# A change to a kernel

A Trainium2 kernel in raw Bass for eight cores. Each change is traced through the code before it is run; then its result is given, and at the end why.

## The inputs

From the reference program:

~~~python
kernel_name = 'mk_adaln_d1_jaxref_1024_6d6243'
~~~

The reference program's inputs, by name, type and shape, before any split over the cores:

~~~text
L0_attn_x: float32 [8, 4096, 1024]
L0_attn_k1: float32 [16, 1024]
L0_attn_k2: float32 [16, 1024]
L0_attn_k3: float32 [16, 1024]
L0_attn_a1: float32 [16, 64, 1]
L0_attn_a2: float32 [16, 64, 1]
L0_attn_b1: float32 [16, 64, 1]
L0_attn_b2: float32 [16, 64, 1]
L0_attn_c: float32 [16, 64, 1]
L0_attn_value_weight: float32 [16, 1024, 64]
L0_attn_output_weight: float32 [16, 1024, 64]
L0_ffn_routing_token: float32 [1024]
L0_ffn_light_gamma: float32 [1024]
L0_ffn_light_w1: float32 [1024, 512]
L0_ffn_light_b1: float32 [512]
L0_ffn_light_w2: float32 [512, 1024]
L0_ffn_light_b2: float32 [1024]
L0_ffn_heavy_gamma: float32 [1024]
L0_ffn_heavy_w1: float32 [1024, 4096]
L0_ffn_heavy_b1: float32 [4096]
L0_ffn_heavy_w2: float32 [4096, 1024]
L0_ffn_heavy_b2: float32 [1024]
L0_c: float32 [8, 1024]
L0_wmod: float32 [1024, 6144]
~~~

## The kernel

This version passes the check below. Parts that the changes do not touch are left out, as marked.

~~~python
import numpy as np
from contextlib import ExitStack
import concourse.bass as bass
import concourse.mybir as mybir
from concourse.bass_utils import run_bass_kernel_spmd
F32 = mybir.dt.float32
BF16 = mybir.dt.bfloat16
I32 = mybir.dt.int32
AF = mybir.ActivationFunctionType
ALU = mybir.AluOpType
AX = mybir.AxisListType
IOA = bass.IndirectOffsetOnAxis
B, N, D = 8, 4096, 1024
H = 16
NCH = 32
STR = 1028
NSUP = 1024
NG = NSUP // 128
NITER = 49
NBIS = 46
DH, DL = 4096, 512
BIGF = float(1 << 20)
PIH = 1.5707963267948966
NEARLY = 17
FIX_CHUNKS, FIX_PER = 7, 7
BIS_CHUNKS, BIS_PER = 16, 3
NXS = 8
MASK_CHUNK = FIX_CHUNKS + BIS_CHUNKS
class Count:
    def __init__(self):
        self.n = 0
    def up(self):
        self.n += 1
        return 1
SEMS = (
    "consts_sp", "consts_pool", "cvec", "wm0", "wm1", "wv", "k123", "ow", "rtok",
    "mod_out", "mod_in", "iota", "gb_row", "lb2", "hb2", "lb1", "lg", "hg", "lw1", "lw2",
    "onesq", "onesqb", "hw1", "hw2_0", "hw2_1", "hw2_2", "hw2_3", "scat0", "scat1", "scat2", "goff", "hb1",
    "xg0", "xg1", "y_add", "spill", "y0", "y1",
    "silu", "modmm", "modev", "modrow_a", "modrow_b", "mabs", "modfT", "modf", "modfb", "bc_mm", "bc_ev",
    "sbr_red", "sbr_mm", "sbr_ev", "bias_mm", "bias_ev", "folded", "trig_b", "sinu", "g12", "cosv", "pmm", "pev",
    "arena", "kcol",
    "negm", "stat1", "hbf", "hbf_used", "hTe", "xproj", "vals", "proj_read", "cr", "dx", "pe2x", "p2c", "p2e",
    "cv", "vals_read", "cum", "tot", "carry", "t1", "den_read", "rden", "num", "outbf", "outbf_used", "oTe", "oproj",
    "xm", "negm2", "stat2", "h2b", "stat3", "sred", "st2", "z2w",
    "dve", "act",
    "gb_mm", "gb_ev", "lb2g", "hb2g", "lwf", "es_in", "es", "rt_v", "rt_t", "rt_own", "dve2",
    "l_hbf", "l_tp", "l_hT", "l_w1", "l_gel", "l_tp2", "l_oT", "l_w2", "l_xo", "hw1f", "hw2f", "slots",
    "h_hbf", "h_tp", "h_hT", "h_w1", "h_gel", "h_tp2", "h_oT", "h_w2", "h_ev",
)
def build():
    nc = bass.Bass("TRN2", target_bir_lowering=False)
    T = {}
    S = {}
    with ExitStack() as ctx:
        _declare(nc, ctx, T)
        for name in SEMS:
            S[name] = ctx.enter_context(nc.semaphore(name))
        for k in range(NXS):
            S["x", k] = ctx.enter_context(nc.semaphore(f"x{k}"))
        with nc.Block() as block:
            @block.sync
            def _(e):
                sp_program(e, T, S)
            @block.scalar
            def _(e):
                act_program(e, T, S)
            @block.vector
            def _(e):
                dve_program(e, T, S, nc)
            @block.tensor
            def _(e):
                pe_program(e, T, S)
            @block.gpsimd
            def _(e):
                pool_program(e, T, S)
    return nc
def _declare(nc, ctx, T):
    def d(name, shape, dtype=F32, kind="ExternalInput"):
        T[name] = nc.dram_tensor(name, list(shape), dtype, kind=kind).ap()
    def sb(name, shape, dtype=F32):
        T[name] = ctx.enter_context(nc.sbuf_tensor(name, list(shape), dtype))[:]
    def ps(name, shape, dtype=F32):
        T[name] = ctx.enter_context(nc.psum_tensor(name, list(shape), dtype))[:]
# ... lines 85 to 97 left out
    d("d_goff", [NSUP, 8], I32, kind="Internal")
    ps("pVA", [128, 512]); ps("pVB", [128, 512]); ps("pX", [128, 512])
    ps("pCA", [128, 512]); ps("pCB", [128, 512]); ps("pCR", [128, 512])
    ps("pT", [128, 1024], BF16); ps("pTOT", [128, 512])
    sb("x", [128, NCH * STR])
    sb("WVb", [128, 8 * 1024], BF16)
    sb("OWb", [128, 8 * 1024], BF16)
    sb("K123b", [128, 8 * 48], BF16)
    sb("Ub", [128, 128], BF16)
    sb("idb", [128, 128], BF16)
    sb("ones1b", [1, 128], BF16); sb("ones1f", [1, 128], F32)
    sb("rsb", [4, 3 * 128], BF16); sb("oh3b", [128, 9], BF16)
    sb("biasrow", [1, 1072], BF16)
    sb("CB1b", [128, 1024]); sb("SBb", [128, 1024]); sb("Rb", [128, 1024])
    sb("carry_acc", [4, 512])
    sb("cvt", [128, 1024], BF16)
    sb("sbr_col", [128, 1])
    sb("p1s", [128, 512]); sb("p2s", [128, 512])
    sb("s_sb", [128, NCH]); sb("es", [128, NCH])
    sb("hbf", [128, 1024], BF16); sb("hT", [128, 1024], BF16)
    sb("crbf", [128, 16], BF16)
    sb("carry", [4, 512], BF16)
    sb("big1", [128, 2048])
    sb("outbf", [128, 1024], BF16); sb("outT", [128, 1024], BF16)
    sb("cp1", [128, 16]); sb("cpc", [128, 16]); sb("dxc", [128, 32]); sb("dx", [128, 32])
    sb("p2c", [128, 16]); sb("p2e", [128, 16]); sb("pe2x", [128, 16])
    sb("den", [128, 16]); sb("rden", [128, 16]); sb("dent", [128, 16])
    sb("bst", [128, 8]); sb("bcnt", [128, 1], BF16)
    sb("h2", [128, 1024])
    sb("tA", [128, 1]); sb("tB", [128, 1]); sb("tC", [128, 1]); sb("tD", [128, 1])
    sb("tE", [128, 1]); sb("tG", [128, 1]); sb("tH", [128, 1])
    sb("r0", [1, 8]); sb("kcol", [128, 6])
    x = T["x"]
    base = NEARLY * STR
    def xv(off, nfloat):
        assert off + nfloat <= (NCH - NEARLY) * STR, (off, nfloat)
        return x[:, base + off: base + off + nfloat]
    T["v_g1"] = xv(0, 1024)
    T["v_g2"] = xv(1024, 1024)
    T["v_sv"] = xv(2048, 256)
    T["v_cvv"] = xv(2304, 256)
    T["v_su"] = xv(2560, 128)
    T["v_cu"] = xv(2688, 128)
    T["v_rr"] = xv(2816, 128)
    T["v_ncr"] = xv(2944, 32)
    T["v_wpc"] = (xv(3072, 1024).bitcast(BF16), xv(4096, 1024).bitcast(BF16))
    T["v_GAb"] = xv(5120, 1024)
    T["v_row1"] = xv(6144, 1024)[0:1, :]
    T["v_row2"] = xv(7168, 1024)[0:1, :]
    T["v_stg"] = xv(8192, 128)[0:48, :]
    T["modrow"] = xv(8704, 6144)[0:1, :]
    T["modF"] = xv(14848, 48)
    T["modFb"] = xv(14896, 24).bitcast(BF16)
    T["trigp"] = xv(14920, 40)
    T["tF3"] = T["p2s"][:, 96:128]
    T["slot_i32"] = T["p2s"][:, 384:416].bitcast(I32)
    T["eqb"] = T["p2s"][:, 416:432].bitcast(BF16)
    T["supb"] = T["p2s"][:, 432:448].bitcast(BF16)
    T["rowP"] = T["p2s"][:, 448:480][0:1, :]
    T["rowQ"] = T["p2s"][:, 480:512][0:1, :]
    T["hb2gb"] = T["carry_acc"][:, 0:512].bitcast(BF16)[0:1, :]
    T["tF"] = T["p1s"][:, 416:448]
    T["tF2"] = T["p1s"][:, 448:480]
    T["t1v"] = T["big1"][:, 0:1024]
    T["t2v"] = T["big1"][:, 1024:2048]
    T["z2"] = T["big1"][:, 1024:2048]
    T["z2a"] = T["big1"][:, 0:1024]
    T["hb1bA"] = T["Rb"][:, 0:1024].bitcast(BF16)[0:1, :]
    T["hb1bB"] = T["big1"][:, 0:1024].bitcast(BF16)[0:1, :]
# ... lines 167 to 190 left out
    T["h_tps"] = (T["pT"], T["pTOTb"])
def xrow(T, c):
    return T["x"][:, c * STR: c * STR + 1024]
def pad(T, c, k):
    return T["x"][:, c * STR + 1024 + k: c * STR + 1024 + k + 1]
def heads(ap, n):
    return ap.rearrange("p (h a) -> p h a", h=n)
def per_head(ap, n):
    return ap.unsqueeze(2).to_broadcast([128, n, 64])
def sp_program(e, T, S):
# ... lines 201 to 205 left out
    for c in range(NEARLY):
        if c >= NXS:
            e.wait_ge(S["x", c % NXS], 16 * (c // NXS))
        e.dma_start(xrow(T, c), T["x_in"][c * 128:(c + 1) * 128, :]).then_inc(S["x", c % NXS], 16)
    e.wait_ge(S["modrow_a"], 2)
    e.wait_ge(S["modrow_b"], 2)
# ... lines 212 to 216 left out
    for c in range(NEARLY, NCH):
        if c >= NXS:
            e.wait_ge(S["x", c % NXS], 16 * (c // NXS))
        e.dma_start(xrow(T, c), T["x_in"][c * 128:(c + 1) * 128, :]).then_inc(S["x", c % NXS], 16)
    for c in range(NCH):
        e.wait_ge(S["st2"], c + 1)
        e.dma_start(T["d_x"][c * 128:(c + 1) * 128, :],
                    T["x"][:, c * STR:(c + 1) * STR]).then_inc(S["spill"], 16)
    e.wait_ge(S["sred"], NCH)
    e.dma_start(T["Rb"][0:1, 0:1024], T["d_mod"][0:1, 5120:6144]).then_inc(S["gb_row"], 16)
    e.dma_start(T["h2"][0:1, 0:1024], T["lb2"]).then_inc(S["lb2"], 16)
    e.dma_start(T["dx"][:, 0:8], T["lgF"]).then_inc(S["lg"], 16)
    e.dma_start(T["dx"][:, 8:16], T["hgF"]).then_inc(S["hg"], 16)
    e.dma_start(T["iotaw"], T["c_iotaw"]).then_inc(S["iota"], 16)
    e.wait_ge(S["oproj"], NCH)
# ... lines 232 to 235 left out
        z = T["t1v"] if c % 2 == 0 else T["t2v"]
        e.wait_ge(S["l_xo"], c + 1)
        e.dma_start(T["y"][c * 128:(c + 1) * 128, :], z).then_inc(S["y0" if c % 2 == 0 else "y1"], 16)
    for k, n in enumerate((11, 11, 10)):
        e.wait_ge(S[f"scat{k}"], 16 * n)
    e.dma_start(T["goff"].rearrange("p (g k) -> p g k", g=NG),
                T["d_goff"].rearrange("(g p) k -> p g k", p=128)).then_inc(S["goff"], 16)
    e.wait_ge(S["y0"], 16 * 16)
    e.wait_ge(S["y1"], 16 * 16)
    e.wait_ge(S["spill"], 16 * NCH)
    e.wait_ge(S["y_add"], 16 * NG)
def pool_program(e, T, S):
    e.dma_start(T["idb"], T["c_id"]).then_inc(S["consts_pool"], 16)
    e.dma_start(T["Ub"], T["c_U"]).then_inc(S["consts_pool"], 16)
    e.dma_start(T["ones1b"], T["c_ones1"]).then_inc(S["consts_pool"], 16)
    e.dma_start(T["rsb"], T["c_rs"]).then_inc(S["consts_pool"], 16)
    e.dma_start(T["oh3b"], T["c_oh3"]).then_inc(S["consts_pool"], 16)
    for q in range(3):
        for s8 in range(8):
            k = q * 8 + s8
            if k >= 2:
                e.wait_ge(S["modmm"], k - 1)
            e.dma_start(T["v_wpc"][k % 2],
                        T["wmod"][s8 * 128:(s8 + 1) * 128, q * 2048:(q + 1) * 2048]).then_inc(S[f"wm{k % 2}"], 16)
    e.dma_start(T["WVb"].rearrange("p (s o) -> p s o", s=8),
                T["WV"].rearrange("(s p) o -> p s o", p=128)).then_inc(S["wv"], 16)
    e.dma_start(T["K123b"].rearrange("p (s o) -> p s o", s=8),
                T["K123"].rearrange("(s p) o -> p s o", p=128)).then_inc(S["k123"], 16)
    e.dma_start(T["OWb"].rearrange("p (s o) -> p s o", s=8),
                T["OW"].rearrange("(s p) o -> p s o", p=128)).then_inc(S["ow"], 16)
    bc = e.alloc_register("bc")
    e.reg_mov(bc, NSUP - 1)
    for c in range(NCH):
        e.wait_ge(S["t1"], c + 1)
        e.tensor_tensor(T["t1v"], T["t1v"], T["t2v"], ALU.add).then_inc(S["num"], 1)
        e.wait_ge(S["num"], c + 1)
        e.wait_ge(S["rden"], c + 1)
        if c > 0:
            e.wait_ge(S["outbf_used"], c)
        e.tensor_tensor(heads(T["outbf"], 16), heads(T["t1v"], 16), per_head(T["rden"], 16),
                        ALU.mult).then_inc(S["outbf"], 1)
    e.wait_ge(S["sred"], NCH)
    e.dma_start(T["lb1b"], T["lb1"]).then_inc(S["lb1"], 16)
    e.wait_ge(S["vals"], NCH)
    e.dma_start(T["v_lw1b"].rearrange("p (s o) -> p s o", s=8),
                T["lw1"].rearrange("(s p) o -> p s o", p=128)).then_inc(S["lw1"], 16)
    e.dma_start(T["v_lw2b"].rearrange("p (s o) -> p s o", s=4),
                T["lw2"].rearrange("(s p) o -> p s o", p=128)).then_inc(S["lw2"], 16)
    e.wait_ge(S["oproj"], NCH)
    e.dma_start(T["onesqb"], T["c_ones2"]).then_inc(S["onesqb"], 16)
    e.wait_ge(S["y0"], 16 * 8)
    e.wait_ge(S["y1"], 16 * 8)
    e.wait_ge(S["spill"], 16 * NCH)
    for p in range(4):
        e.dma_start(T["v_hw1b"].rearrange("p (s o) -> p s o", s=8)[:, :, p * 1024:(p + 1) * 1024],
                    T["hw1"].rearrange("(s p) o -> p s o", p=128)[:, :, p * 1024:(p + 1) * 1024]).then_inc(S["hw1"], 16)
    e.wait_ge(S["y0"], 16 * 16)
    e.wait_ge(S["y1"], 16 * 16)
    for p in range(4):
        e.dma_start(T["v_hw2b"][:, p * 8192:(p + 1) * 8192].rearrange("p (s o) -> p s o", s=8),
                    T["hw2"][p * 1024:(p + 1) * 1024, :].rearrange("(s p) o -> p s o", p=128)).then_inc(S[f"hw2_{p}"], 16)
    e.wait_ge(S["iota"], 16)
    e.wait_ge(S["slots"], 1)
    for c in range(NCH):
        if c >= 3:
            e.wait_ge(S[f"scat{c % 3}"], 16 * (c // 3))
        e.indirect_dma_start(T["d_goff"], IOA(T["slot_i32"][:, c:c + 1], 0),
                             T["iotaw"][:, c * 8:(c + 1) * 8], None,
                             bounds_check=bc, oob_is_err=False).then_inc(S[f"scat{c % 3}"], 16)
    e.wait_ge(S["hw2f"], 4)
    e.dma_start(T["hb1bA"], T["hb1"][0:1, 0:2048]).then_inc(S["hb1"], 16)
    e.dma_start(T["hb1bB"], T["hb1"][0:1, 2048:4096]).then_inc(S["hb1"], 16)
    e.wait_ge(S["goff"], 16)
    def gather(g):
        if g >= 2:
            e.wait_ge(S["h_hbf"], g - 1)
        e.indirect_dma_start(T["xg"][g % 2], None, T["d_x"],
                             IOA(T["goff"][:, g * 8: g * 8 + 1], 0)).then_inc(S[f"xg{g % 2}"], 16)
    for g in range(NG):
        gather(g)
        if g > 0:
# ... lines 317 to 319 left out
            e.indirect_dma_start(T["y"], IOA(T["goff"][:, (g - 1) * 8: (g - 1) * 8 + 1], 0),
                                 T["h_f"][(g - 1) % 2], None, compute_op=ALU.add).then_inc(S["y_add"], 16)
    e.wait_ge(S["h_ev"], NG)
    e.wait_ge(S["y_add"], 16 * (NG - 1))
    e.indirect_dma_start(T["y"], IOA(T["goff"][:, (NG - 1) * 8: (NG - 1) * 8 + 1], 0),
                         T["h_f"][(NG - 1) % 2], None, compute_op=ALU.add).then_inc(S["y_add"], 16)
def act_program(e, T, S):
    act = Count()
    mr = T["modrow"]
    row1, row2 = T["v_row1"], T["v_row2"]
    e.wait_ge(S["cvec"], 16)
    e.activation(T["hbf"][:, 0:8], T["h2"][:, 0:8], AF.Silu).then_inc(S["silu"], 1)
    for q in range(3):
        e.wait_ge(S["modmm"], 8 * (q + 1))
# ... lines 334 to 352 left out
            e.copy(T[dst][:, hcol * 512:(hcol + 1) * 512], T["pVB"]).then_inc(S["bc_ev"], 1)
    e.wait_ge(S["sbr_mm"], 1)
    e.copy(T["sbr_col"], T["pVB"][:, 0:1]).then_inc(S["sbr_ev"], 1)
    for grp, (lo, hi) in enumerate(((0, 512), (512, 1024), (1024, 1072))):
        e.wait_ge(S["bias_mm"], grp + 1)
        e.copy(T["biasrow"][:, lo:hi], T["pCB"][0:1, 0:hi - lo]).then_inc(S["bias_ev"], 1)
    tg = T["trigp"]
    e.wait_ge(S["consts_sp"], 64)
    e.wait_ge(S["trig_b"], 1)
    e.wait_ge(S["kcol"], 1)
    n = 0
    for ser in range(2):
        acol = tg[:, 16 * ser: 16 * ser + 8]
        bcol = tg[:, 16 * ser + 8: 16 * ser + 16]
        bpi = T["dx"] if ser == 0 else T["dxc"]
        pdst = T["p1s"] if ser == 0 else T["p2s"]
        for k in range(8):
            if n > 0:
                e.wait_ge(S["g12"], n)
            e.activation(T["v_su"], T["v_rr"], AF.Sin, scale=acol[:, k:k + 1]).then_inc(S["sinu"], 1)
            e.activation(T["v_cu"], T["v_rr"], AF.Sin, bias=T["kcol"][:, 0:1],
                         scale=acol[:, k:k + 1]).then_inc(S["sinu"], 1)
            e.activation(T["v_sv"][:, k * 32:(k + 1) * 32], T["v_ncr"], AF.Sin,
                         bias=bcol[:, k:k + 1], scale=acol[:, k:k + 1])
            e.activation(T["v_cvv"][:, k * 32:(k + 1) * 32], T["v_ncr"], AF.Sin,
                         bias=bpi[:, k:k + 1], scale=acol[:, k:k + 1]).then_inc(S["cosv"], 1)
            n += 1
            for hh in range(2):
                h = 2 * k + hh
                e.wait_ge(S["pmm"], 16 * ser + h + 1)
                e.copy(pdst[:, h * 32:(h + 1) * 32], T["pX"][:, 0:32]).then_inc(S["pev"], 1)
    def second_norm(c):
        e.wait_ge(S["negm2"], c + 1)
        if c > 0:
            e.wait_ge(S["sred"], c)
        e.activation(T["z2a"], xrow(T, c), AF.Square, bias=T["tE"][:, 0:1],
                     accum_out=T["tG"][:, 0:1]).then_inc(S["act"], act.up())
        e.wait_ge(S["act"], act.n)
        e.activation(T["tG"], T["tG"], AF.Ln, scale=T["kcol"][:, 1:2],
                     bias=T["kcol"][:, 2:3]).then_inc(S["act"], act.up())
        e.wait_ge(S["act"], act.n)
        e.activation(T["tG"], T["tG"], AF.Exp, scale=T["kcol"][:, 3:4]).then_inc(S["stat2"], 1)
        e.wait_ge(S["h2b"], c + 1)
        e.activation(T["z2a"], T["h2"], AF.Square, accum_out=T["tH"][:, 0:1]).then_inc(S["act"], act.up())
        e.wait_ge(S["act"], act.n)
        e.activation(T["tH"], T["tH"], AF.Ln, bias=T["kcol"][:, 4:5]).then_inc(S["act"], act.up())
        e.wait_ge(S["act"], act.n)
        e.activation(T["tH"], T["tH"], AF.Exp, scale=T["kcol"][:, 3:4],
                     bias=T["kcol"][:, 5:6]).then_inc(S["stat3"], 1)
    def copy_out(c):
        e.wait_ge(S["outbf_used"], c + 1)
        if c > 0:
            e.wait_ge(S["oproj"], c)
        e.copy(T["outT"], T["pT"]).then_inc(S["oTe"], 1)
    for c in range(NCH):
        e.wait_ge(S["negm"], c + 1)
        if c > 0:
            e.wait_ge(S["hbf_used"], c)
        e.activation(T["hbf"], xrow(T, c), AF.Square, bias=T["tB"][:, 0:1],
                     accum_out=T["tC"][:, 0:1]).then_inc(S["act"], act.up())
        e.wait_ge(S["act"], act.n)
        e.activation(T["tC"], T["tC"], AF.Ln, scale=T["kcol"][:, 1:2],
                     bias=T["kcol"][:, 2:3]).then_inc(S["act"], act.up())
        e.wait_ge(S["act"], act.n)
        e.activation(T["tC"], T["tC"], AF.Exp, scale=T["kcol"][:, 3:4]).then_inc(S["stat1"], 1)
        e.wait_ge(S["hbf_used"], c + 1)
        if c > 0:
            e.wait_ge(S["vals"], c)
        e.copy(T["hT"], T["pT"]).then_inc(S["hTe"], 1)
        if c > 0:
            copy_out(c - 1)
        e.wait_ge(S["proj_read"], c + 1)
        if c > 0:
            e.wait_ge(S["tot"], c)
            e.wait_ge(S["rden"], c)
        e.activation(T["crbf"], T["cpc"], AF.Exp).then_inc(S["cr"], 1)
        e.activation(T["dx"], T["dxc"], AF.Exp).then_inc(S["dx"], 1)
        e.wait_ge(S["p2c"], c + 1)
        e.activation(T["p2e"], T["p2c"], AF.Exp).then_inc(S["p2e"], 1)
        if c > 0:
            second_norm(c - 1)
    copy_out(NCH - 1)
    second_norm(NCH - 1)
    for hcol in range(2):
        e.wait_ge(S["gb_mm"], hcol + 1)
        e.copy(T["GBb2"][:, hcol * 512:(hcol + 1) * 512], T["pX"]).then_inc(S["gb_ev"], 1)
    e.wait_ge(S["es_in"], 1)
    e.activation(T["es"], T["tF"], AF.Exp).then_inc(S["es"], 1)
    for c in range(NCH):
        e.wait_ge(S["l_tp"], c + 1)
        if c > 0:
            e.wait_ge(S["l_w1"], c)
        e.copy(T["hT"], T["pT"]).then_inc(S["l_hT"], 1)
        e.wait_ge(S["l_w1"], c + 1)
        e.activation(T["outbf"][:, 0:512], T["pVA"], AF.Gelu).then_inc(S["l_gel"], 1)
        e.wait_ge(S["l_tp2"], c + 1)
        if c > 0:
# ... lines 450 to 464 left out
def routing_dve(e, T, S, nc):
# ... lines 466 to 468 left out
    def count(src):
        with nc.allow_low_precision(reason="integer chunk counts, exact in bf16"):
            return e.reduce_sum(T["bcnt"], src, axis=AX.X)
    def shifts():
        for sft in (1, 2, 4, 8, 16):
            e.wait_ge(S["rt_own"], own.n)
            e.tensor_tensor(T["rowQ"][:, sft:NCH], T["rowP"][:, sft:NCH], T["rowP"][:, 0:NCH - sft], ALU.add)
            e.tensor_copy(T["rowQ"][:, 0:sft], T["rowP"][:, 0:sft]).then_inc(S["rt_own"], own.up())
            e.wait_ge(S["rt_own"], own.n)
            e.tensor_copy(T["rowP"], T["rowQ"]).then_inc(S["rt_own"], own.up())
        e.wait_ge(S["rt_own"], own.n)
# ... lines 480 to 482 left out
    for i in range(NITER):
        e.tensor_single_scalar(T["tF"], T["es"], bst[:, 5:6], ALU.min).then_inc(S["rt_own"], own.up())
        e.wait_ge(S["rt_own"], own.n)
        e.reduce_sum(bst[:, 6:7], T["tF"], axis=AX.X).then_inc(S["rt_v"], 1)
        tp.up()
        e.wait_ge(S["rt_t"], tp.n)
# ... lines 489 to 495 left out
    for i in range(NBIS):
        e.tensor_tensor(bst[:, 2:3], bst[:, 0:1], bst[:, 1:2], ALU.add).then_inc(S["rt_own"], own.up())
        e.wait_ge(S["rt_own"], own.n)
        e.tensor_scalar(bst[:, 2:3], bst[:, 2:3], 0.5, None, ALU.mult).then_inc(S["rt_own"], own.up())
# ... lines 500 to 505 left out
        e.tensor_scalar(bst[:, 3:4], T["pX"][:, 4:5], 1024.0, None, ALU.is_ge)
        e.tensor_tensor(bst[:, 4:5], bst[:, 2:3], bst[:, 0:1], ALU.subtract).then_inc(S["rt_own"], own.up())
        e.wait_ge(S["rt_own"], own.n)
        e.scalar_tensor_tensor(bst[:, 0:1], bst[:, 4:5], bst[:, 3:4], bst[:, 0:1],
                               ALU.mult, ALU.add).then_inc(S["rt_own"], own.up())
        e.wait_ge(S["rt_own"], own.n)
        e.tensor_tensor(bst[:, 4:5], bst[:, 1:2], bst[:, 2:3], ALU.subtract).then_inc(S["rt_own"], own.up())
        e.wait_ge(S["rt_own"], own.n)
        e.scalar_tensor_tensor(bst[:, 1:2], bst[:, 4:5], bst[:, 3:4], bst[:, 2:3],
                               ALU.mult, ALU.add).then_inc(S["rt_own"], own.up())
        e.wait_ge(S["rt_own"], own.n)
        yield
    e.tensor_single_scalar(T["gehi"], T["tF2"], bst[:, 1:2], ALU.is_ge)
    e.tensor_single_scalar(T["tF3"], T["tF2"], bst[:, 0:1], ALU.is_ge).then_inc(S["rt_own"], own.up())
    e.wait_ge(S["rt_own"], own.n)
    e.tensor_tensor(T["eqm"], T["tF3"], T["gehi"], ALU.subtract).then_inc(S["rt_own"], own.up())
    count(T["gehi"]).then_inc(S["rt_v"], 1)
    tp.up()
    e.wait_ge(S["rt_t"], tp.n)
    e.wait_ge(S["rt_own"], own.n)
    e.tensor_scalar(bst[:, 7:8], T["pX"][:, 4:5], -1.0, 1024.0, ALU.mult, ALU.add)
    e.tensor_copy(T["eqb"], T["eqm"]).then_inc(S["rt_v"], 1)
    tp.up()
    e.wait_ge(S["rt_t"], tp.n)
    e.tensor_copy(T["rowP"], T["pX"][0:1, 64:96]).then_inc(S["rt_own"], own.up())
    shifts()
    e.tensor_tensor(T["rowP"], T["rowP"], T["pX"][0:1, 64:96], ALU.subtract).then_inc(S["rt_v"], 1)
    tp.up()
    e.wait_ge(S["rt_t"], tp.n)
    e.tensor_tensor(T["tF3"], T["pX"][:, 32:64], T["eqm"], ALU.subtract).then_inc(S["rt_own"], own.up())
    e.wait_ge(S["rt_own"], own.n)
    e.tensor_single_scalar(T["tF3"], T["tF3"], bst[:, 7:8], ALU.is_lt).then_inc(S["rt_own"], own.up())
    e.wait_ge(S["rt_own"], own.n)
    e.tensor_tensor(T["tF3"], T["tF3"], T["eqm"], ALU.mult).then_inc(S["rt_own"], own.up())
    e.wait_ge(S["rt_own"], own.n)
    e.tensor_tensor(T["msk"], T["gehi"], T["tF3"], ALU.add).then_inc(S["rt_own"], own.up())
    e.wait_ge(S["rt_own"], own.n)
    e.tensor_copy(T["supb"], T["msk"]).then_inc(S["rt_v"], 1)
# ... lines 544 to 546 left out
    shifts()
    e.tensor_tensor(T["rowP"], T["rowP"], T["pX"][0:1, 64:96], ALU.subtract).then_inc(S["rt_v"], 1)
    tp.up()
    e.wait_ge(S["rt_t"], tp.n)
    e.tensor_tensor(T["tF3"], T["pX"][:, 32:64], T["msk"], ALU.subtract).then_inc(S["rt_own"], own.up())
    e.wait_ge(S["rt_own"], own.n)
    e.scalar_tensor_tensor(T["tF"], T["msk"], -BIGF, T["tF3"], ALU.mult, ALU.add).then_inc(S["rt_own"], own.up())
    e.wait_ge(S["rt_own"], own.n)
    e.tensor_scalar(T["tF"], T["tF"], BIGF, None, ALU.add).then_inc(S["rt_own"], own.up())
    e.wait_ge(S["rt_own"], own.n)
    e.tensor_copy(T["slot_i32"], T["tF"]).then_inc(S["slots"], 1)
# ... lines 558 to 586 left out
def routing_steps(c):
    if c < FIX_CHUNKS:
        return FIX_PER
    if c < MASK_CHUNK:
        return min(BIS_PER, NBIS - BIS_PER * (c - FIX_CHUNKS))
    return 1 if c == MASK_CHUNK else 0
def dve_program(e, T, S, nc):
    dve = Count()
    mr = T["modrow"]
    row1, row2 = T["v_row1"], T["v_row2"]
    for i, v in enumerate((PIH, 1.0 / D, 1e-5, -0.5, 1e-24, 3.4657359027997265)):
        m = e.memset(T["kcol"][:, i:i + 1], v)
    m.then_inc(S["kcol"], 1)
    for c in range(NEARLY):
        e.wait_ge(S["x", c % NXS], 16 * (c // NXS + 1))
        e.memset(T["x"][:, c * STR + 1024: (c + 1) * STR], 0.0)
    e.wait_ge(S["modev"], 4)
    e.tensor_scalar(mr[:, 1024:2048], mr[:, 1024:2048], 1.0, None, ALU.add).then_inc(S["modrow_a"], 1)
    e.wait_ge(S["mabs"], 2)
    e.tensor_scalar(row2, row2, 0.25, None, ALU.max).then_inc(S["dve"], dve.up())
    e.wait_ge(S["dve"], dve.n)
    e.tensor_mul(mr[:, 2048:3072], row1, row2).then_inc(S["modrow_a"], 1)
    e.wait_ge(S["modev"], 12)
    e.tensor_scalar(mr[:, 4096:5120], mr[:, 4096:5120], 1.0, None, ALU.add).then_inc(S["modrow_b"], 1)
    e.wait_ge(S["mabs"], 4)
    e.tensor_scalar(row2, row2, 0.25, None, ALU.max).then_inc(S["dve"], dve.up())
    e.wait_ge(S["dve"], dve.n)
    e.tensor_mul(mr[:, 5120:6144], row1, row2).then_inc(S["modrow_b"], 1)
    e.wait_ge(S["rtok"], 16)
    e.wait_ge(S["modrow_b"], 2)
    e.tensor_mul(row2, mr[:, 3072:4096], row1).then_inc(S["dve"], dve.up())
    e.wait_ge(S["dve"], dve.n)
    e.reduce_sum(T["r0"][:, 0:1], row2, axis=AX.X).then_inc(S["sbr_red"], 1)
    e.wait_ge(S["bias_ev"], 3)
    e.wait_ge(S["modf"], 1)
# ... lines 622 to 628 left out
        e.tensor_scalar(w, w, T["modF"][:, 8 + s: 9 + s], None, ALU.mult).then_inc(S["folded"], 1)
    e.wait_ge(S["ow"], 16)
    e.wait_ge(S["bc_ev"], 8)
    for s in range(8):
        w = T["OWb"][:, s * 1024:(s + 1) * 1024]
        e.tensor_tensor(w, w, T["v_GAb"], ALU.mult).then_inc(S["folded"], 1)
    tg = T["trigp"]
    e.wait_ge(S["consts_sp"], 64)
    e.tensor_scalar(T["dx"][:, 0:8], tg[:, 8:16], PIH, None, ALU.add)
    e.tensor_scalar(T["dxc"][:, 0:8], tg[:, 24:32], PIH, None, ALU.add).then_inc(S["trig_b"], 1)
    for ser in range(2):
        for k in range(8):
            n = 8 * ser + k
            if ser == 1:
                e.wait_ge(S["pev"], 2 * n)
            e.wait_ge(S["sinu"], 2 * n + 1)
            e.tensor_scalar(T["v_g1"][:, k * 128:(k + 1) * 128], T["v_su"], tg[:, 32 + k:33 + k], None, ALU.mult)
            e.wait_ge(S["sinu"], 2 * n + 2)
            e.tensor_scalar(T["v_g2"][:, k * 128:(k + 1) * 128], T["v_cu"], tg[:, 32 + k:33 + k],
                            None, ALU.mult).then_inc(S["g12"], 1)
    e.wait_ge(S["pev"], 32)
    e.wait_ge(S["sbr_ev"], 1)
    e.wait_ge(S["modfb"], 1)
    e.wait_ge(S["folded"], 16)
    e.engine_nop().then_inc(S["arena"], 1)
    for c in range(NEARLY, NCH):
        e.wait_ge(S["x", c % NXS], 16 * (c // NXS + 1))
        e.memset(T["x"][:, c * STR + 1024: (c + 1) * STR], 0.0)
    e.memset(T["carry"], 0.0)
    e.memset(T["carry_acc"], 0.0).then_inc(S["carry"], 1)
    def first_norm(c):
        e.wait_ge(S["x", c % NXS], 16 * (c // NXS + 1))
        e.reduce_sum(T["tA"], xrow(T, c), axis=AX.X).then_inc(S["dve"], dve.up())
        e.wait_ge(S["dve"], dve.n)
        e.tensor_scalar(T["tB"], T["tA"], -1.0 / D, None, ALU.mult).then_inc(S["negm"], 1)
        e.wait_ge(S["stat1"], c + 1)
        e.wait_ge(S["negm"], c + 1)
        e.tensor_scalar(T["hbf"], xrow(T, c), T["tB"][:, 0:1], T["tC"][:, 0:1],
                        ALU.add, ALU.mult).then_inc(S["hbf"], 1)
    def running_sums(c):
        e.wait_ge(S["tot"], c + 1)
        e.wait_ge(S["carry"], c + 1)
        e.tensor_tensor(T["carry_acc"][0:3, :], T["carry_acc"][0:3, :], T["pTOT"][0:3, :],
                        ALU.add).then_inc(S["dve"], dve.up())
        e.wait_ge(S["dve"], dve.n)
        e.tensor_copy(T["carry"][0:3, :], T["carry_acc"][0:3, :]).then_inc(S["carry"], 1)
        if c > 0:
            e.wait_ge(S["outbf"], c)
            e.wait_ge(S["sred"], c)
        e.wait_ge(S["pe2x"], c + 1)
        e.tensor_tensor(heads(T["t1v"][:, 0:512], 8), heads(T["pCA"], 8),
                        per_head(T["pe2x"][:, 0:8], 8), ALU.mult)
        e.tensor_tensor(heads(T["t1v"][:, 512:1024], 8), heads(T["pCB"], 8),
                        per_head(T["pe2x"][:, 8:16], 8), ALU.mult).then_inc(S["t1"], 1)
        e.tensor_tensor(T["den"], T["pCR"][:, 0:16], T["pe2x"], ALU.mult).then_inc(S["den_read"], 1)
        e.wait_ge(S["den_read"], c + 1)
        e.tensor_tensor(T["dent"], T["den"], T["dx"][:, 0:16], ALU.add).then_inc(S["dve"], dve.up())
        e.wait_ge(S["dve"], dve.n)
        e.reciprocal(T["rden"], T["dent"]).then_inc(S["rden"], 1)
    def projections(c):
        e.wait_ge(S["xproj"], c + 1)
        e.tensor_tensor(T["cp1"], T["pCA"][:, 0:16], T["p1s"][:, c::NCH], ALU.add).then_inc(S["dve"], dve.up())
        e.wait_ge(S["dve"], dve.n)
        e.tensor_scalar(T["cpc"], T["cp1"], -20.0, 20.0, ALU.max, ALU.min)
        e.tensor_scalar(T["dxc"], T["pCA"][:, 16:48], -20.0, 20.0, ALU.max, ALU.min).then_inc(S["proj_read"], 1)
        e.tensor_scalar(T["p2c"], T["p2s"][:, c::NCH], -20.0, 20.0, ALU.max, ALU.min).then_inc(S["p2c"], 1)
        e.wait_ge(S["p2e"], c + 1)
        e.wait_ge(S["dx"], c + 1)
        e.tensor_mul(T["pe2x"], T["p2e"], T["dx"][:, 16:32]).then_inc(S["pe2x"], 1)
        e.wait_ge(S["vals"], c + 1)
        e.wait_ge(S["cr"], c + 1)
        e.tensor_tensor(heads(T["cvA"], 8), heads(T["pVA"], 8), per_head(T["crbf"][:, 0:8], 8), ALU.mult)
        e.tensor_tensor(heads(T["cvB"], 8), heads(T["pVB"], 8), per_head(T["crbf"][:, 8:16], 8),
                        ALU.mult).then_inc(S["cv"], 1)
        if c > 0:
            e.wait_ge(S["num"], c)
        e.tensor_tensor(heads(T["t2v"][:, 0:512], 8), heads(T["pVA"], 8),
                        per_head(T["dx"][:, 0:8], 8), ALU.mult)
        e.tensor_tensor(heads(T["t2v"][:, 512:1024], 8), heads(T["pVB"], 8),
                        per_head(T["dx"][:, 8:16], 8), ALU.mult).then_inc(S["vals_read"], 1)
    def second_norm(c):
        xc = xrow(T, c)
        e.wait_ge(S["oproj"], c + 1)
        e.tensor_tensor(xc[:, 0:512], xc[:, 0:512], T["pX"], ALU.add)
        e.tensor_tensor(xc[:, 512:1024], xc[:, 512:1024], T["pCR"], ALU.add).then_inc(S["xm"], 1)
        e.wait_ge(S["xm"], c + 1)
        e.reduce_sum(T["tD"], xc, axis=AX.X).then_inc(S["dve"], dve.up())
        e.wait_ge(S["dve"], dve.n)
        e.tensor_scalar(T["tE"], T["tD"], -1.0 / D, None, ALU.mult).then_inc(S["negm2"], 1)
        e.wait_ge(S["stat2"], c + 1)
        e.tensor_copy(pad(T, c, 0), T["tG"])
        e.wait_ge(S["negm2"], c + 1)
        e.tensor_copy(pad(T, c, 1), T["tE"])
        e.tensor_scalar(T["z2a"], xc, T["tE"][:, 0:1], T["tG"][:, 0:1], ALU.add, ALU.mult).then_inc(S["z2w"], 1)
        e.wait_ge(S["z2w"], c + 1)
        e.tensor_tensor(T["h2"], T["z2a"], T["CB1b"], ALU.mult).then_inc(S["dve"], dve.up())
        e.wait_ge(S["dve"], dve.n)
        e.tensor_tensor(T["h2"], T["h2"], T["SBb"], ALU.add).then_inc(S["h2b"], 1)
        e.wait_ge(S["stat3"], c + 1)
        e.tensor_copy(pad(T, c, 2), T["tH"]).then_inc(S["st2"], 1)
        e.wait_ge(S["h2b"], c + 1)
        e.tensor_tensor(T["z2a"], T["h2"], T["Rb"], ALU.mult).then_inc(S["dve"], dve.up())
        e.wait_ge(S["dve"], dve.n)
        e.reduce_sum(T["tD"], T["z2a"], axis=AX.X).then_inc(S["sred"], 1)
        e.wait_ge(S["sred"], c + 1)
        e.tensor_tensor(T["s_sb"][:, c:c + 1], T["tD"], T["sbr_col"], ALU.add).then_inc(S["dve"], dve.up())
    for c in range(NCH):
        first_norm(c)
        if c > 0:
            running_sums(c - 1)
        projections(c)
        if c > 0:
            second_norm(c - 1)
    running_sums(NCH - 1)
    second_norm(NCH - 1)
    e.wait_ge(S["lb2"], 16)
    e.wait_ge(S["gb_ev"], 2)
    e.tensor_tensor(T["lb2gb"], T["h2"][0:1, 0:1024], T["GBb2"][0:1, 0:1024], ALU.mult).then_inc(S["lb2g"], 1)
    e.wait_ge(S["dve"], dve.n)
    e.tensor_scalar(T["tF"], T["s_sb"], 64.0, None, ALU.min).then_inc(S["es_in"], 1)
    e.wait_ge(S["hb2"], 16)
# ... lines 750 to 752 left out
    for s in range(8):
        w = T["v_lw1b"][:, s * 512:(s + 1) * 512]
        e.tensor_scalar(w, w, T["dx"][:, s:s + 1], None, ALU.mult)
    e.wait_ge(S["lw2"], 16)
    for s in range(4):
# ... lines 758 to 761 left out
    for c in range(NCH):
        for _ in range(routing_steps(c)):
            next(routing, None)
        xc = xrow(T, c)
        z = T["t1v"] if c % 2 == 0 else T["t2v"]
        e.tensor_tensor(T["den"][:, 0:1], pad(T, c, 0), pad(T, c, 2), ALU.mult).then_inc(S["dve2"], 1)
        e.wait_ge(S["dve2"], 3 * c + 1)
        if c >= 2:
            e.wait_ge(S["y0" if c % 2 == 0 else "y1"], 16 * (c // 2))
        e.tensor_scalar(z, xc, pad(T, c, 1), T["den"][:, 0:1], ALU.add, ALU.mult).then_inc(S["dve2"], 1)
        e.wait_ge(S["dve2"], 3 * c + 2)
        e.tensor_tensor(T["h2"], z, T["CB1b"], ALU.mult).then_inc(S["dve2"], 1)
        e.wait_ge(S["dve2"], 3 * c + 3)
        if c > 0:
            e.wait_ge(S["l_tp"], c)
        e.scalar_tensor_tensor(T["hbf"], T["SBb"], pad(T, c, 2), T["h2"],
                               ALU.mult, ALU.add).then_inc(S["l_hbf"], 1)
        e.wait_ge(S["l_w2"], c + 1)
        e.tensor_tensor(z[:, 0:512], xc[:, 0:512], T["pCA"], ALU.add)
        e.tensor_tensor(z[:, 512:1024], xc[:, 512:1024], T["pCB"], ALU.add).then_inc(S["l_xo"], 1)
        if 17 <= c <= 24:
            s = c - 17
# ... lines 784 to 786 left out
            w = T["v_hw1b"][:, s * 4096:(s + 1) * 4096]
            e.tensor_scalar(w, w, T["dx"][:, 8 + s: 9 + s], None, ALU.mult).then_inc(S["hw1f"], 1)
    for p in range(4):
        e.wait_ge(S[f"hw2_{p}"], 16)
# ... lines 791 to 794 left out
    def prepare(g):
# ... lines 796 to 801 left out
        e.tensor_scalar(T["z2"], xg[:, 0:1024], xg[:, 1025:1026], T["rden"][:, 0:1],
                        ALU.add, ALU.mult).then_inc(S["dve2"], 1)
        e.wait_ge(S["dve2"], 3 * NCH + 3 * g + 2)
        e.tensor_tensor(T["h2"], T["z2"], T["CB1b"], ALU.mult).then_inc(S["dve2"], 1)
        e.wait_ge(S["dve2"], 3 * NCH + 3 * g + 3)
        if g > 0:
            e.wait_ge(S["h_tp"], g)
        e.scalar_tensor_tensor(T["hbf"], T["SBb"], xg[:, 1026:1027], T["h2"],
                               ALU.mult, ALU.add).then_inc(S["h_hbf"], 1)
    for g in range(NG):
        prepare(g)
# ... lines 813 to 824 left out
def pe_program(e, T, S):
    e.wait_ge(S["silu"], 1)
    for q in range(3):
        for s8 in range(8):
# ... lines 829 to 832 left out
            for g, bank in enumerate(("pVA", "pVB", "pX", "pCA")):
                m = e.matmul(T[bank][0:1, :], T["hbf"][:, s8:s8 + 1],
                             T["v_wpc"][k % 2][:, g * 512:(g + 1) * 512], start=(s8 == 0), stop=(s8 == 7))
            m.then_inc(S["modmm"], 1)
# ... lines 837 to 879 left out
    def cumulate(c):
        e.wait_ge(S["cv"], c + 1)
        e.wait_ge(S["carry"], c + 1)
        e.wait_ge(S["proj_read"], c + 1)
        e.matmul(T["pCA"], T["Ub"], T["cvA"], start=True, stop=False)
        e.matmul(T["pCA"], T["rsb"][:, 0:128], T["carry"], start=False, stop=True)
# ... lines 886 to 895 left out
    def project(c):
        e.wait_ge(S["hbf"], c + 1)
        if c >= 2:
            e.wait_ge(S["oTe"], c - 1)
        elif c == 1:
            e.wait_ge(S["hTe"], c)
        for j in range(8):
            m = e.transpose(T["pT"][:, j * 128:(j + 1) * 128], T["hbf"][:, j * 128:(j + 1) * 128], T["idb"])
        m.then_inc(S["hbf_used"], 1)
        e.wait_ge(S["hTe"], c + 1)
        if c > 0:
            e.wait_ge(S["t1"], c)
# ... lines 908 to 911 left out
        e.matmul(T["pCA"][:, 0:48], T["ones1b"], T["biasrow"][:, 1024:1072],
                 start=False, stop=True).then_inc(S["xproj"], 1)
        for j in range(8):
            e.matmul(T["pVA"], T["hT"][:, j * 128:(j + 1) * 128],
# ... lines 916 to 919 left out
        e.matmul(T["pVB"], T["ones1b"], T["biasrow"][:, 512:1024],
                 start=False, stop=True).then_inc(S["vals"], 1)
    def out_project(c):
        e.wait_ge(S["outbf"], c + 1)
# ... lines 924 to 960 left out
    for c in range(NCH):
# ... lines 962 to 966 left out
        for j in range(8):
            m = e.transpose(T["pT"][:, j * 128:(j + 1) * 128], T["hbf"][:, j * 128:(j + 1) * 128], T["idb"])
        m.then_inc(S["l_tp"], 1)
        e.wait_ge(S["l_hT"], c + 1)
# ... lines 971 to 990 left out
    def hb1slice(p):
        if p < 2:
            return T["hb1bA"][:, p * 1024:(p + 1) * 1024]
        return T["hb1bB"][:, (p - 2) * 1024:(p - 1) * 1024]
# ... lines 995 to 1034 left out
    for g in range(NG):
# ... lines 1036 to 1038 left out
        for j in range(8):
            m = e.transpose(T["pTOTb"][:, j * 128:(j + 1) * 128], T["hbf"][:, j * 128:(j + 1) * 128], T["idb"])
        m.then_inc(S["h_tp"], 1)
        e.wait_ge(S["h_hT"], g + 1)
# ... lines 1043 to 1049 left out
def _host_inputs(inputs, core):
# ... lines 1051 to 1056 left out
    WV = vw.transpose(1, 0, 2).reshape(D, H * 64)
    OW = ow.transpose(0, 2, 1).reshape(H * 64, D)
    K123 = np.concatenate([k1.T, k2.T, k3.T], axis=1)
    def fmaj(v):
        return f(np.asarray(v, np.float32).reshape(8, 128).T)
    def hpf(v):
        v = np.asarray(v, np.float32).reshape(H, 64)
        out = np.empty((128, 8), np.float32)
        for k in range(8):
            out[0:64, k] = v[2 * k]
            out[64:128, k] = v[2 * k + 1]
        return out
    trigF = np.concatenate([hpf(inputs["L0_attn_a1"]), hpf(inputs["L0_attn_b1"]),
                            hpf(inputs["L0_attn_a2"]), hpf(inputs["L0_attn_b2"]),
                            hpf(inputs["L0_attn_c"])], axis=1)
    r = (np.arange(128, dtype=np.float64) / (N - 1)).astype(np.float32)
    cg = ((128.0 * np.arange(NCH, dtype=np.float64)) / (N - 1)).astype(np.float32)
# ... lines 1074 to 1080 left out
    return {
# ... lines 1082 to 1104 left out
        "c_ncrow": f(np.broadcast_to(cg, (128, NCH)).copy()),
        "c_iotaw": f(np.repeat(tok[:, :, None], 8, axis=2).reshape(128, NCH * 8)),
    }
def kernel(**inputs):
    nc = build()
    in_maps = [_host_inputs(inputs, core) for core in range(B)]
    res = run_bass_kernel_spmd(nc, in_maps, core_ids=list(range(B)))
    out = np.stack([np.asarray(res.results[i]["y"]) for i in range(B)], axis=0)
    return out.astype(np.float32)
~~~

## The check

Each version is built for the chip and then run in the instruction-level simulator with its race detector on. The run must end, and the outputs must be finite and agree with the reference within bounds. A version can fail by a data race, a semaphore race, a deadlock, NaN or inf, wrong values, a read of memory that it has not written, or a refusal by the build. The simulator fills memory that was never written with NaN and refuses most reads of bytes that still belong to an earlier tile.

## Change 1, to the kernel above

~~~diff
--- before.py
+++ after.py
@@ -40,7 +40,7 @@
     "silu", "modmm", "modev", "modrow_a", "modrow_b", "mabs", "modfT", "modf", "modfb", "bc_mm", "bc_ev",
     "sbr_red", "sbr_mm", "sbr_ev", "bias_mm", "bias_ev", "folded", "trig_b", "sinu", "g12", "cosv", "pmm", "pev",
     "arena", "kcol",
-    "negm", "stat1", "hbf", "hbf_used", "hTe", "xproj", "vals", "proj_read", "cr", "dx", "pe2x", "p2c", "p2e",
+    "negm", "stat1", "var2", "hbf", "hbf_used", "hTe", "xproj", "vals", "proj_read", "cr", "dx", "pe2x", "p2c", "p2e",
     "cv", "vals_read", "cum", "tot", "carry", "t1", "den_read", "rden", "num", "outbf", "outbf_used", "oTe", "oproj",
     "xm", "negm2", "stat2", "h2b", "stat3", "sred", "st2", "z2w",
     "dve", "act",
@@ -127,6 +127,8 @@
     sb("tA", [128, 1]); sb("tB", [128, 1]); sb("tC", [128, 1]); sb("tD", [128, 1])
     sb("tE", [128, 1]); sb("tG", [128, 1]); sb("tH", [128, 1])
     sb("r0", [1, 8]); sb("kcol", [128, 6])
+    T["bn1"] = T["bn2"] = T["dent"][:, 0:12]
+    T["mv1"] = T["mv2"] = T["dent"][:, 12:14]
     x = T["x"]
     base = NEARLY * STR
     def xv(off, nfloat):
@@ -265,7 +267,16 @@
                 T["OW"].rearrange("(s p) o -> p s o", p=128)).then_inc(S["ow"], 16)
     bc = e.alloc_register("bc")
     e.reg_mov(bc, NSUP - 1)
+    def rstd1(c):
+        e.wait_ge(S["negm"], c + 1)
+        e.tensor_scalar(T["tC"], T["tA"], 1e-5, -0.5, ALU.add, ALU.pow).then_inc(S["stat1"], 1)
+    def rstd2(c):
+        e.wait_ge(S["var2"], c + 1)
+        e.tensor_scalar(T["tG"], T["tD"], 1e-5, -0.5, ALU.add, ALU.pow).then_inc(S["stat2"], 1)
+    rstd1(0)
     for c in range(NCH):
+        if c + 1 < NCH:
+            rstd1(c + 1)
         e.wait_ge(S["t1"], c + 1)
         e.tensor_tensor(T["t1v"], T["t1v"], T["t2v"], ALU.add).then_inc(S["num"], 1)
         e.wait_ge(S["num"], c + 1)
@@ -274,6 +285,7 @@
             e.wait_ge(S["outbf_used"], c)
         e.tensor_tensor(heads(T["outbf"], 16), heads(T["t1v"], 16), per_head(T["rden"], 16),
                         ALU.mult).then_inc(S["outbf"], 1)
+        rstd2(c)
     e.wait_ge(S["sred"], NCH)
     e.dma_start(T["lb1b"], T["lb1"]).then_inc(S["lb1"], 16)
     e.wait_ge(S["vals"], NCH)
@@ -382,16 +394,6 @@
                 e.wait_ge(S["pmm"], 16 * ser + h + 1)
                 e.copy(pdst[:, h * 32:(h + 1) * 32], T["pX"][:, 0:32]).then_inc(S["pev"], 1)
     def second_norm(c):
-        e.wait_ge(S["negm2"], c + 1)
-        if c > 0:
-            e.wait_ge(S["sred"], c)
-        e.activation(T["z2a"], xrow(T, c), AF.Square, bias=T["tE"][:, 0:1],
-                     accum_out=T["tG"][:, 0:1]).then_inc(S["act"], act.up())
-        e.wait_ge(S["act"], act.n)
-        e.activation(T["tG"], T["tG"], AF.Ln, scale=T["kcol"][:, 1:2],
-                     bias=T["kcol"][:, 2:3]).then_inc(S["act"], act.up())
-        e.wait_ge(S["act"], act.n)
-        e.activation(T["tG"], T["tG"], AF.Exp, scale=T["kcol"][:, 3:4]).then_inc(S["stat2"], 1)
         e.wait_ge(S["h2b"], c + 1)
         e.activation(T["z2a"], T["h2"], AF.Square, accum_out=T["tH"][:, 0:1]).then_inc(S["act"], act.up())
         e.wait_ge(S["act"], act.n)
@@ -405,16 +407,6 @@
             e.wait_ge(S["oproj"], c)
         e.copy(T["outT"], T["pT"]).then_inc(S["oTe"], 1)
     for c in range(NCH):
-        e.wait_ge(S["negm"], c + 1)
-        if c > 0:
-            e.wait_ge(S["hbf_used"], c)
-        e.activation(T["hbf"], xrow(T, c), AF.Square, bias=T["tB"][:, 0:1],
-                     accum_out=T["tC"][:, 0:1]).then_inc(S["act"], act.up())
-        e.wait_ge(S["act"], act.n)
-        e.activation(T["tC"], T["tC"], AF.Ln, scale=T["kcol"][:, 1:2],
-                     bias=T["kcol"][:, 2:3]).then_inc(S["act"], act.up())
-        e.wait_ge(S["act"], act.n)
-        e.activation(T["tC"], T["tC"], AF.Exp, scale=T["kcol"][:, 3:4]).then_inc(S["stat1"], 1)
         e.wait_ge(S["hbf_used"], c + 1)
         if c > 0:
             e.wait_ge(S["vals"], c)
@@ -658,13 +650,20 @@
     e.memset(T["carry_acc"], 0.0).then_inc(S["carry"], 1)
     def first_norm(c):
         e.wait_ge(S["x", c % NXS], 16 * (c // NXS + 1))
-        e.reduce_sum(T["tA"], xrow(T, c), axis=AX.X).then_inc(S["dve"], dve.up())
+        xc = xrow(T, c)
+        e.bn_stats(T["bn1"][:, 0:6], xc[:, 0:512])
+        e.bn_stats(T["bn1"][:, 6:12], xc[:, 512:1024]).then_inc(S["dve"], dve.up())
         e.wait_ge(S["dve"], dve.n)
-        e.tensor_scalar(T["tB"], T["tA"], -1.0 / D, None, ALU.mult).then_inc(S["negm"], 1)
+        e.bn_aggr(T["mv1"], T["bn1"]).then_inc(S["dve"], dve.up())
+        e.wait_ge(S["dve"], dve.n)
+        e.tensor_copy(T["tB"], T["mv1"][:, 0:1])
+        e.tensor_copy(T["tA"], T["mv1"][:, 1:2]).then_inc(S["negm"], 1)
         e.wait_ge(S["stat1"], c + 1)
         e.wait_ge(S["negm"], c + 1)
-        e.tensor_scalar(T["hbf"], xrow(T, c), T["tB"][:, 0:1], T["tC"][:, 0:1],
-                        ALU.add, ALU.mult).then_inc(S["hbf"], 1)
+        if c > 0:
+            e.wait_ge(S["hbf_used"], c)
+        e.tensor_scalar(T["hbf"], xc, T["tB"][:, 0:1], T["tC"][:, 0:1],
+                        ALU.subtract, ALU.mult).then_inc(S["hbf"], 1)
     def running_sums(c):
         e.wait_ge(S["tot"], c + 1)
         e.wait_ge(S["carry"], c + 1)
@@ -712,9 +711,13 @@
         e.tensor_tensor(xc[:, 0:512], xc[:, 0:512], T["pX"], ALU.add)
         e.tensor_tensor(xc[:, 512:1024], xc[:, 512:1024], T["pCR"], ALU.add).then_inc(S["xm"], 1)
         e.wait_ge(S["xm"], c + 1)
-        e.reduce_sum(T["tD"], xc, axis=AX.X).then_inc(S["dve"], dve.up())
+        e.bn_stats(T["bn2"][:, 0:6], xc[:, 0:512])
+        e.bn_stats(T["bn2"][:, 6:12], xc[:, 512:1024]).then_inc(S["dve"], dve.up())
         e.wait_ge(S["dve"], dve.n)
-        e.tensor_scalar(T["tE"], T["tD"], -1.0 / D, None, ALU.mult).then_inc(S["negm2"], 1)
+        e.bn_aggr(T["mv2"], T["bn2"]).then_inc(S["dve"], dve.up())
+        e.wait_ge(S["dve"], dve.n)
+        e.tensor_copy(T["tD"], T["mv2"][:, 1:2]).then_inc(S["var2"], 1)
+        e.tensor_scalar(T["tE"], T["mv2"][:, 0:1], -1.0, None, ALU.mult).then_inc(S["negm2"], 1)
         e.wait_ge(S["stat2"], c + 1)
         e.tensor_copy(pad(T, c, 0), T["tG"])
         e.wait_ge(S["negm2"], c + 1)
~~~

### Trace

1. Hunks in order.
 - `SEMS`: adds `var2`.
 - `_declare`: `bn1`/`bn2` alias `dent[:, 0:12]`, and `mv1`/`mv2` alias `dent[:, 12:14]`.
 - Pool: `rstd1` reads `tA`, writes `tC`, increments `stat1`. `rstd2` reads `tD`, writes `tG`, increments `stat2`. `rstd1(0)` runs before the loop, `rstd1(c+1)` at the head of each trip, `rstd2(c)` at its tail.
 - ACT: `second_norm` loses the Square/Ln/Exp for `tG` with its `negm2` and `sred` waits. The main loop loses the same trio for `tC` with its `negm` and `hbf_used` waits.
 - DVE `first_norm`: `bn_stats`/`bn_aggr` through `dent`, copies to `tB` and `tA`, a new `hbf_used` wait, `ALU.subtract`.
 - DVE `second_norm`: the same statistics through `dent`, `tD` = variance with `var2`, `tE` = negated mean with `negm2`.

2. Semaphore and space. One name joins a list of well under 200, against 256 per core. No new SBUF is allocated. `dent` is `[128, 16]` and the aliases end at column 14, so they stay inside it.

3. Does the `dent` alias clobber live data? Its other user is `running_sums`: `e.tensor_tensor(T["dent"], T["den"], ...)`, a wait on `dve`, then `reciprocal(T["rden"], T["dent"])`. The DVE order for trip c=5 is `first_norm(5)`, `running_sums(4)`, `projections(5)`, `second_norm(4)`. In `first_norm(5)`, `mv1` is copied out, and `wait_ge(S["negm"], 6)` follows the second copy before `running_sums(4)` overwrites `dent`. The `reciprocal` precedes `bn2` on the strict FIFO engine, with `projections(5)` and the `oproj` wait in between; Pool uses `rden`, not `dent`. `second_norm(4)` reads `mv2` twice, then waits on `negm2`, before trip 6 rewrites it. No interval overlaps.

4. Same-engine read-after-write. The Trainium skill's VectorE page warns that a DVE result read by the next DVE instruction needs a semaphore. Both `bn_stats` precede an increment of `dve` and `wait_ge(S["dve"], dve.n)`; `bn_aggr` then has its own increment and wait before `mv1` is read. The copy to `tB` has no increment, but the following copy to `tA` carries `negm`, and `wait_ge(S["negm"], c + 1)` stands before `tB` is used as a scalar. On a FIFO engine the later completion covers the earlier copy, and another DVE instruction lies between them. In `second_norm`, `tE` has its `negm2` wait before it is read. The added reads are therefore all separated by a wait.

5. Shapes and values. Each `bn_stats` takes 512 fp32 elements and gives 6 numbers; two make 12, and `bn_aggr` gives 2, which are used as mean at column 0 and variance at column 1. The skill does not describe these two instructions' layouts; equal halves make the combined population variance that of 1024 elements. The old formula was exp(-0.5·ln(sumsq/1024 + 1e-5)); the new one is (var + 1e-5)^-0.5, the same quantity. `tB` is now +mean and `hbf` uses `subtract`. `tE` is -mean and the unchanged `z2a` line uses `ALU.add`; `pad(T, c, 1)` keeps the negative sign that the later `tensor_scalar(z, xc, pad(T, c, 1), ..., ALU.add, ALU.mult)` expects. The signs agree at every use.

6. Legality of the Pool operands. `tA`, `tC`, `tD`, `tG` are SBUF `[128, 1]` fp32; no PSUM is touched. The skill does not say whether `ALU.pow` is accepted on Pool, so a little doubt remains, with no printed line against it.

7. Can `tA` or `tC` race between Pool and DVE? First trip: DVE writes `tA`, `negm`=1; Pool `rstd1(0)` waits `negm` 1, writes `tC`, `stat1`=1; DVE waits `stat1` 1 and reads `tC`. `tA` is rewritten only in `first_norm(1)`, after that wait. Pool rewrites `tC` in `rstd1(1)` after `negm` 2, which follows DVE's `hbf(0)`; DVE also passed `xproj` 1 in between, which hangs on PE reading that `hbf`. Trip 16: `negm` 17, `stat1` 17, the same shape. The last call is `rstd1(31)` in Pool trip 30; trip 31 is guarded by `if c + 1 < NCH`.

8. The same for `tD` and `tG`. `tD` gets the variance and `var2` = c+1; Pool reads it, giving `stat2` = c+1. DVE's next write to `tD`, the `reduce_sum` of `z2a`, lies after `wait_ge(S["stat2"], c + 1)`. Pool rewrites `tG` only after `var2` c+2, later in DVE order than the pad copy and the `z2a` scalar read, with `z2w` and `sred` waited in between. Single producers, monotone counts: no semaphore has two possible sources.

9. Does the Pool order deadlock? Trip 0: `rstd1(0)` serves `first_norm(0)`; `projections(0)` proceeds. `rstd1(1)` waits for `negm` 2, which DVE reaches without anything more from Pool. `running_sums(0)` then gives `t1` 1 and `rden` 1; Pool makes `num` 1 and `outbf` 1. `projections(1)` waits `num` 1, satisfied. `second_norm(0)` waits `oproj` 1, fed by `outbf`; it gives `var2` 1, and Pool's `rstd2(0)` returns `stat2` 1. DVE then enters `first_norm(2)`, with `negm` 3 awaited by Pool's `rstd1(2)`. Middle: `rstd2(15)`, then `rstd1(17)` at Pool trip 16, against DVE's `second_norm(15)`, then `first_norm(17)`: the same order. End: Pool trip 31 waits `t1` 32 from `running_sums(31)`, and `rstd2(31)` waits `var2` 32 from `second_norm(31)`. No cycle is seen; PE bodies are partly left out but unaltered.

10. Lost ACT waits in `second_norm`. The remaining Square writes `z2a` (`big1[:, 0:1024]`, also `t1v`) after `h2b` c+1. That is incremented after DVE's `h2 = z2a * CB1b` passed its `dve` wait, so the reader has finished; DVE's own next write of `z2a` follows `stat3`. DVE now writes `z2a` without an ACT Square before it. Is Pool still reading `t1v`? `oproj` c+1 needs `outbf` c+1, whose instruction was that last reader. The removed `sred` wait is implied, since `h2b` c+1 follows the previous trip's `sred` in DVE order. `tH` is rewritten only after `h2b` c+1, past the preceding pad copy.

11. Lost ACT waits in the main loop. `hbf_used` c is needed before `hbf` is overwritten; DVE now has `if c > 0: e.wait_ge(S["hbf_used"], c)` directly before its write. For c=0, PE's modulation reads of `hbf` precede `modev` 12, which DVE awaited. ACT's next instruction waits `hbf_used` c+1, which itself requires `hbf` c+1, so the dropped `negm` ordering persists through PE. ACT no longer reads `x`, so DVE's in-place update loses one reader.

12. Weighing. The riskiest new access is the triple use of `dent`; the `negm`, `rden` and `negm2` sequence with DVE's own waits closes it. The next is Pool taking part in a two-way handshake inside the loop, which the order in step 9 satisfies from first to last trip. What remains uncertain is `pow` on Pool and the builder's view of the statistics operands, neither contradicted by the printed lines. The forecast is that the version passes.

Verdict before the run: it passes the check (chance of passing: 82 in 100).

### Result

The version was refused by the build.

~~~text
AssertionError: tensor_scalar on nc.gpsimd: op0=add and op1=pow must each be one of bypass, add, subtract, mult, max, min, is_equal, is_gt, is_ge, is_le, is_lt, the Pool engine's TENSOR_SCALAR op set (neuron-cc: NCC_IXCG966 "Instruction engine check failed (Pool)"; a bit-vector op pair is a Vector-engine-only form there, NCC_IBIR766). not_equal and the bit-vector ops run on nc.vector.tensor_scalar; divide, pow, mod and abs_max on neither engine's tensor_scalar
  line 74, in build: @block.gpsimd
  line 76, in _: pool_program(e, T, S)
  line 276, in pool_program: rstd1(0)
  line 272, in rstd1: e.tensor_scalar(T["tC"], T["tA"], 1e-5, -0.5, ALU.add, ALU.pow).then_inc(S["stat1"], 1)
~~~

## Trying a fix

The message refuses `op0=add and op1=pow` in a `tensor_scalar` on `nc.gpsimd`: `add` is in the printed Pool set, `pow` is not. The change's `rstd1` emits that pair at line 272, called at line 276 by `rstd1(0)` before the loop. `rstd2` holds the same slip and would be refused next. Moving the lines to DVE is no cure, since the message puts `pow` on neither engine's `tensor_scalar`. A repair must supply (var + 1e-5)^-0.5 by accepted instructions, ordered after `negm` or `var2`. ACT already has the means: Ln with bias `kcol[:, 2:3]` (1e-5), then Exp with scale `kcol[:, 3:4]` (-0.5). Two `[128, 1]` activations per norm keep the change's `bn_stats` statistics and its removal of the full-row Squares for the variances.

~~~diff
--- before.py
+++ after.py
@@ -268,14 +268,5 @@
     bc = e.alloc_register("bc")
     e.reg_mov(bc, NSUP - 1)
-    def rstd1(c):
-        e.wait_ge(S["negm"], c + 1)
-        e.tensor_scalar(T["tC"], T["tA"], 1e-5, -0.5, ALU.add, ALU.pow).then_inc(S["stat1"], 1)
-    def rstd2(c):
-        e.wait_ge(S["var2"], c + 1)
-        e.tensor_scalar(T["tG"], T["tD"], 1e-5, -0.5, ALU.add, ALU.pow).then_inc(S["stat2"], 1)
-    rstd1(0)
     for c in range(NCH):
-        if c + 1 < NCH:
-            rstd1(c + 1)
         e.wait_ge(S["t1"], c + 1)
         e.tensor_tensor(T["t1v"], T["t1v"], T["t2v"], ALU.add).then_inc(S["num"], 1)
@@ -286,5 +277,4 @@
         e.tensor_tensor(heads(T["outbf"], 16), heads(T["t1v"], 16), per_head(T["rden"], 16),
                         ALU.mult).then_inc(S["outbf"], 1)
-        rstd2(c)
     e.wait_ge(S["sred"], NCH)
     e.dma_start(T["lb1b"], T["lb1"]).then_inc(S["lb1"], 16)
@@ -395,4 +385,8 @@
                 e.copy(pdst[:, h * 32:(h + 1) * 32], T["pX"][:, 0:32]).then_inc(S["pev"], 1)
     def second_norm(c):
+        e.wait_ge(S["var2"], c + 1)
+        e.activation(T["tG"], T["tD"], AF.Ln, bias=T["kcol"][:, 2:3]).then_inc(S["act"], act.up())
+        e.wait_ge(S["act"], act.n)
+        e.activation(T["tG"], T["tG"], AF.Exp, scale=T["kcol"][:, 3:4]).then_inc(S["stat2"], 1)
         e.wait_ge(S["h2b"], c + 1)
         e.activation(T["z2a"], T["h2"], AF.Square, accum_out=T["tH"][:, 0:1]).then_inc(S["act"], act.up())
@@ -408,4 +402,8 @@
         e.copy(T["outT"], T["pT"]).then_inc(S["oTe"], 1)
     for c in range(NCH):
+        e.wait_ge(S["negm"], c + 1)
+        e.activation(T["tC"], T["tA"], AF.Ln, bias=T["kcol"][:, 2:3]).then_inc(S["act"], act.up())
+        e.wait_ge(S["act"], act.n)
+        e.activation(T["tC"], T["tC"], AF.Exp, scale=T["kcol"][:, 3:4]).then_inc(S["stat1"], 1)
         e.wait_ge(S["hbf_used"], c + 1)
         if c > 0:
~~~

No `pow` remains. ACT gives `stat1` and `stat2` once per trip, in the places where the passing kernel gave them, so the engine order brings no new cycle. `tA` and `tD` are rewritten only after those counts; `tC` and `tG` only after the next `negm` or `var2`. No space or semaphore is added. The open risk is a second fault hidden so far, in the `bn_stats` and `bn_aggr` operands or the `dent` alias; it weighs moderately. Chance of passing: 84 in 100.

The patched version passed the check.

The pass confirms that, with `pow` gone, the build accepts the rest of change 1, and that the `bn_stats` statistics and the `dent` alias satisfy the check; the patched version was not run on a chip. The patch cures the fault. It gives up the part that moved the reciprocal standard deviation to Pool: ScalarE keeps a `[128, 1]` Ln and Exp for each norm. No hunk was tested alone.

## Why change 1 failed

The deciding rule comes from the build: an engine's `tensor_scalar` takes only the ALU ops in that engine's set, and a power is in neither the Pool set nor the Vector one. Before the change these lines were protected because ScalarE formed the power as Ln followed by Exp, and the printed Pool compute used only `ALU.add` and `ALU.mult`.

On a chip. The build refuses this version, so no program exists and nothing reaches a chip.

The trace in hindsight. Step 6 went wrong. It checked the memory, shape and dtype of the Pool operands, then let "with no printed line against it" count for the legality of `ALU.pow`. The printed code gave a warning: every other ALU op in the printed Pool program is `ALU.add` or `ALU.mult`, no printed instruction used `ALU.pow`, and the removed code took this same power through Ln and Exp on ScalarE. That is a strong hint rather than a proof; the allowed list itself appears only in the message. Step 12 named `pow` as uncertain but ranked the `dent` alias and the Pool handshake above it. Step 10 calls the removed `sred` wait implied, and that holds: DVE waits for `sred` c at the end of its previous `second_norm`, before it raises `h2b` to c+1. The patched version passed without that wait.

To carry over. When a change moves arithmetic to another engine, check each ALU op of each new instruction against that engine's accepted set; an op that the kernel used nowhere before, such as pow in a `tensor_scalar`, is an open risk of a build refusal.
